# A change to a kernel

A Trainium2 kernel in raw Bass. Each change is traced through the code before it is run; then its result is given, and at the end why.

## The inputs

From the reference program:

~~~python
kernel_name = 'mk_prb_d1_jaxref_r4_1e4857'
~~~

The reference program's inputs, by name, type and shape:

~~~text
L0_attn_x: float32 [16, 512, 256]
L0_attn_Wk: float32 [256, 256]
L0_attn_bk: float32 [256]
L0_attn_Wq: float32 [256, 256]
L0_attn_bq: float32 [256]
L0_attn_Wv: float32 [256, 256]
L0_attn_bv: float32 [256]
L0_ffn_W_r: float32 [256, 256]
L0_ffn_W_k: float32 [256, 256]
L0_ffn_W_v: float32 [256, 256]
L0_ffn_mu_r: float32 [256]
L0_ffn_mu_k: float32 [256]
~~~

## The kernel

This version passes the check below. Parts that the changes do not touch are left out, as marked.

~~~python
from concourse import mybir
from contextlib import ExitStack
def attention_and_channel_mix_kernel(nc, x, Wk, bk, Wq, bq, Wv, bv, Wr, Wkf, Wvf, mu_r, mu_k, out):
    F32 = mybir.dt.float32
    F32R = mybir.dt.float32r
    ALU = mybir.AluOpType
    ACT = mybir.ActivationFunctionType
    AX = mybir.AxisListType
    B, S, D = x.shape
    P = 128
    NT = S // P
    NC = D // P
    EPS = 1e-5
    UNIT = float(D) ** -0.5
    MASKED = -1e30
    WARM_UP = 6
    PROB_AT = {3: 0, 2: 512, 0: 896, 1: 1024}
    PROB_COLS = 1280
    PROB_GROUPS = ((0, 512), (512, 1024), (1024, 1280))
    PROB_TILES = ((3,), (2, 0), (1,))
    SCORES = {3: (0, 0), 2: (1, 0), 1: (2, 0), 0: (2, 256)}
    SCORE_ORDER = (3, 2, 1, 0)
    XT_BANK = (3, 4)
    KEY_BANK = (5, 6)
    PROB_BANK = (7, 0, 1)
    GATE_BANK = (2, 5)
    T_BANK = (6, 3)
    V_BANK = (4, 2)
    FFN_BANK = (5, 7)
    ATTN_BANK = (3, 6)
    ATTN_ORDER = (3, 2, 1, 0)
    LAST_ATTN_BANK = {3: 6, 2: 3, 1: 4, 0: 2}
    ctx = ExitStack()
    with ctx:
        def sb(name, shape, dt=F32):
            return ctx.enter_context(nc.sbuf_tensor(name, shape, dt))
        def sem(name):
            return ctx.enter_context(nc.semaphore(name))
        x_all = sb("x_all", [P, B, NT, D])
# ... lines 40 to 48 left out
        v_hi = [sb(f"v_hi{n}", [P, NT, D], F32R) for n in range(2)]
        v_lo = [sb(f"v_lo{n}", [P, NT, D], F32R) for n in range(2)]
        probs = sb("probs", [P, PROB_COLS])
        pT_hi, pT_lo = sb("pT_hi", [P, PROB_COLS], F32R), sb("pT_lo", [P, PROB_COLS], F32R)
        relu = sb("relu", [P, NC, S])
        act = sb("act", [P, NC, S])
        act_hi, act_lo = sb("act_hi", [P, NC, S], F32R), sb("act_lo", [P, NC, S], F32R)
        gate = sb("gate", [P, NT, D])
        stats = sb("stats", [P, NT, 6])
        mv = sb("mv", [P, NT, 2])
        var_eps, rstd = sb("var_eps", [P, NT]), sb("rstd", [P, NT])
        neg_mean, shift_x = sb("neg_mean", [P, NT]), sb("shift_x", [P, NT])
        neg_half = sb("neg_half", [P, NT])
        neg_max, row_sum, inv_sum = sb("neg_max", [P, NT]), sb("row_sum", [P, NT]), sb("inv_sum", [P, NT])
        ident = sb("ident", [P, P])
        mask = sb("mask", [P, 2 * P])
        raw = {n: sb(f"raw_{n}", [P, NC, D]) for n in ("q", "k", "v", "kf", "r", "vf")}
        QKV = {"q": 0, "k": 1, "v": 2}
        bias, shift = sb("bias", [P, 3, NC]), sb("shift", [P, 3, NC])
        row_total, neg_mean_w = sb("row_total", [P, 3, NC]), sb("neg_mean_w", [P, 3, NC])
# ... lines 69 to 72 left out
        psum = ctx.enter_context(nc.psum_tensor("psum", [P, 8, 512], F32))
        def tile_of(banks, i):
            return psum[:, banks[i // 2], (i % 2) * D:(i % 2 + 1) * D]
        def attn_tile(b, i):
            return psum[:, LAST_ATTN_BANK[i], 0:D] if b == B - 1 else tile_of(ATTN_BANK, i)
        def by_tile(bank):
            return psum[:, bank, :].rearrange("p (t d) -> p t d", d=D)
        def score_tile(i, cols):
            bank, at = SCORES[i]
            return psum[:, bank, at:at + cols]
        def f32(ap):
            return ap.bitcast(F32)
        x_loaded = [sem(f"x_loaded_{b}") for b in range(B)]
        x0_loaded = [sem(f"x0_loaded_{h}") for h in range(2)]
        y_stored = sem("y_stored")
# ... lines 88 to 95 left out
        xT_copied, x_hi_ready, x_lo_ready = sem("xT_copied"), sem("x_hi_ready"), sem("x_lo_ready")
# ... lines 97 to 99 left out
        t_ready, t_hi_ready, t_lo_ready = sem("t_ready"), sem("t_hi_ready"), sem("t_lo_ready")
        v_ready, v_hi_ready, v_lo_ready = sem("v_ready"), sem("v_hi_ready"), sem("v_lo_ready")
        masked = sem("masked")
        scores_ready, max_ready, exp_ready = sem("scores_ready"), sem("max_ready"), sem("exp_ready")
        pT_ready, pT_hi_ready, pT_lo_ready = sem("pT_ready"), sem("pT_hi_ready"), sem("pT_lo_ready")
        inv_ready = sem("inv_ready")
        attn_ready, attn_added = sem("attn_ready"), sem("attn_added")
        key_ready, relu_ready = sem("key_ready"), sem("relu_ready")
        act_ready, act_hi_ready, act_lo_ready = sem("act_ready"), sem("act_hi_ready"), sem("act_lo_ready")
        gate_ready, tanh_ready = sem("gate_ready"), sem("tanh_ready")
        ffn_ready, ffn_gated = sem("ffn_ready"), sem("ffn_gated")
        ffn_added = sem("ffn_added")
        y_ready = sem("y_ready")
        total_ready, mean_ready, shift_ready = sem("total_ready"), sem("mean_ready"), sem("shift_ready")
        w_shifted = {n: sem(f"w_shifted_{n}") for n in ("q", "k", "v")}
        w_ready, w_hi_ready, w_lo_ready = sem("w_ready"), sem("w_hi_ready"), sem("w_lo_ready")
        w_whole_ready, mix_w_lo_ready = sem("w_whole_ready"), sem("mix_w_lo_ready")
        W_BANK = {"kf": 0, "m": 5, "v": 2, "r": 1, "vf": 7}
        W_AT = {n: i + 1 for i, n in enumerate(W_BANK)}
        ATTN_W_AT = {"m": 1, "v": 2}
        MIX_W_AT = {"kf": 1, "r": 2, "vf": 3}
        W_SCALE = {"m": 1.0, "v": 1.0, "kf": 1.0, "r": 1.0, "vf": 0.5}
        def by_chunk(n):
            return psum[:, W_BANK[n], :].rearrange("p (c o) -> p c o", o=D)
        block = ctx.enter_context(nc.Block())
        x_v = x.rearrange("b (t p) d -> b p t d", p=P)
        out_v = out.rearrange("b (t p) d -> b p t d", p=P)
        @block.sync
        def _(sp):
            for h in range(2):
                sp.dma_start(x_all[:, 0, 2 * h:2 * h + 2, :], x_v[0, :, 2 * h:2 * h + 2, :]).then_inc(x0_loaded[h], 16)
            def load_w(n, w_in):
                sp.dma_start(raw[n][:, :, :], w_in.rearrange("(o p) c -> p o c", p=P)).then_inc(w_loaded[n], 16)
            load_w("kf", Wkf)
            load_w("v", Wv)
            load_w("r", Wr)
            load_w("vf", Wvf)
            def load(b):
                sp.dma_start(x_all[:, b, :, :], x_v[b]).then_inc(x_loaded[b], 16)
            load(1)
            sp.wait_ge(x_loaded[1], 16)
            load(2)
            sp.wait_ge(x_loaded[2], 16)
            for b in range(B - 1):
                if b + 3 < B:
                    load(b + 3)
                sp.wait_ge(y_ready, 2 * b + 2)
                sp.dma_start(out_v[b], x_all[:, b, :, :]).then_inc(y_stored, 16)
            for n, i in enumerate(ATTN_ORDER):
                sp.wait_ge(attn_added, 4 * (B - 1) + n + 1)
                sp.dma_start(out_v[B - 1, :, i, :], x_all[:, B - 1, i, :]).then_inc(y_stored, 16)
            sp.wait_ge(y_stored, 16 * (B - 1 + NT))
        @block.tensor
        def _(pe):
            def three_passes(dst, parts):
                for n, ((s_hi, s_lo), (m_hi, m_lo)) in enumerate(parts):
                    nc.tensor.matmul(dst, s_hi, m_hi, start=(n == 0), stop=False)
                    nc.tensor.matmul(dst, s_hi, m_lo, start=False, stop=False)
                    last = nc.tensor.matmul(dst, s_lo, m_hi, start=False, stop=(n == len(parts) - 1))
                return last
            def halves(hi, lo, c, cols):
                return hi[:, c, cols], lo[:, c, cols]
            def transpose_x(b):
                pe.wait_ge(xn_ready, 4 * b + 4)
                if b > 0:
                    pe.wait_ge(attn_added, 4 * b - 4)
                    pe.wait_ge(v_lo_ready, 2 * b - 1)
                for c in range(NC):
                    for i in range(NT):
                        last = nc.tensor.transpose(psum[:, XT_BANK[c], i * P:(i + 1) * P],
                                                   xn[:, i, c * P:(c + 1) * P], ident[:, :])
                    last.then_inc(xT_ready, 1)
            def project_t(b):
                pe.wait_ge(x_hi_ready, 2 * b + 2)
                pe.wait_ge(x_lo_ready, 2 * b + 2)
                if b == 0:
                    pe.wait_ge(xT_copied, NC)
                else:
                    pe.wait_ge(relu_ready, 2 * b)
                for d in range(NC):
                    three_passes(psum[:, T_BANK[d], :], [
                        (halves(w_hi["m"], w_lo["m"], c, slice(d * P, (d + 1) * P)), halves(x_hi, x_lo, c, slice(0, S)))
                        for c in range(NC)]).then_inc(t_ready, 1)
            def project_v(b):
                for i in range(NT):
                    if i == 2 and b > 0:
                        pe.wait_ge(tanh_ready, 2 * b - 1)
                    last = three_passes(tile_of(V_BANK, i), [
                        (halves(x_hi, x_lo, c, slice(i * P, (i + 1) * P)), halves(w_hi["v"], w_lo["v"], c, slice(0, D)))
                        for c in range(NC)])
                    if i % 2 == 1:
                        last.then_inc(v_ready, 1)
            def transpose_w(n):
                for c in range(NC):
                    for o in range(NC):
                        last = nc.tensor.transpose(psum[:, W_BANK[n], c * D + o * P:c * D + (o + 1) * P],
                                                   raw[n][:, o, c * P:(c + 1) * P], ident[:, :])
                last.then_inc(w_ready, 1)
# ... lines 198 to 200 left out
            pe.wait_ge(consts_ready, 4)
            pe.wait_ge(w_loaded["kf"], 16)
            transpose_w("kf")
            pe.wait_ge(w_shifted["q"], 2)
# ... lines 205 to 213 left out
            for n in ("r", "vf"):
                pe.wait_ge(w_loaded[n], 16)
                transpose_w(n)
            pe.wait_ge(w_lo_ready, ATTN_W_AT["m"])
            project_t(0)
            pe.wait_ge(w_lo_ready, ATTN_W_AT["v"])
            project_v(0)
            def scores(b):
                pe.wait_ge(t_lo_ready, 2 * b + 2)
                for i in SCORE_ORDER:
                    if b == 0 and i > 1:
                        pe.wait_ge(w_whole_ready, 4 - i)
                    if i == 1:
                        pe.wait_ge(v_lo_ready, 2 * b + 2)
                    if i > 0:
                        last = three_passes(score_tile(i, (i + 1) * P), [
                            (halves(x_hi, x_lo, c, slice(i * P, (i + 1) * P)), halves(t_hi, t_lo, c, slice(0, (i + 1) * P)))
                            for c in range(NC)])
                    else:
                        for c in range(NC):
                            last = nc.tensor.matmul(score_tile(0, P), x_first[:, c, :], t_first[:, c, :],
                                                    start=(c == 0), stop=(c == NC - 1))
                    if i != 1:
                        last.then_inc(scores_ready, 1)
            def keys(b):
                if b == 0:
                    pe.wait_ge(mix_w_lo_ready, MIX_W_AT["kf"])
                else:
                    pe.wait_ge(ffn_gated, 2 * b)
                    pe.wait_ge(attn_added, 4 * b)
                pe.wait_ge(mixk_lo_ready, b + 1)
                for o in range(NC):
                    three_passes(psum[:, KEY_BANK[o], :], [
                        (halves(w_hi["kf"], w_lo["kf"], c, slice(o * P, (o + 1) * P)), halves(mixk_hi, mixk_lo, c, slice(0, S)))
                        for c in range(NC)]).then_inc(key_ready, 1)
            def transpose_probs(b):
                if b == 0:
                    pe.wait_ge(w_whole_ready, MIX_W_AT["vf"])
                pe.wait_ge(exp_ready, 4 * b + 4)
                for g, tiles in enumerate(PROB_TILES):
                    for i in tiles:
                        for j in range(i + 1):
                            at = PROB_AT[i] + j * P
                            last = nc.tensor.transpose(psum[:, PROB_BANK[g], at % 512:at % 512 + P],
                                                       probs[:, at:at + P], ident[:, :])
                    last.then_inc(pT_ready, 1)
            def gates(b):
                if b == 0:
                    pe.wait_ge(mix_w_lo_ready, MIX_W_AT["r"])
                pe.wait_ge(mixr_lo_ready, b + 1)
                for i in range(NT):
                    if i == 2:
                        pe.wait_ge(relu_ready, 2 * b + 1)
                    last = three_passes(tile_of(GATE_BANK, i), [
                        (halves(mixr_hi, mixr_lo, c, slice(i * P, (i + 1) * P)), halves(w_hi["r"], w_lo["r"], c, slice(0, D)))
                        for c in range(NC)])
                    if i % 2 == 1:
                        last.then_inc(gate_ready, 1)
            def channel_mix(b):
                if b == 0:
                    pe.wait_ge(mix_w_lo_ready, MIX_W_AT["vf"])
                pe.wait_ge(act_lo_ready, 2 * b + 2)
                pe.wait_ge(tanh_ready, 2 * b + 2)
                for i in range(NT):
                    if i == 2:
                        pe.wait_ge(pT_lo_ready, 3 * b + 1)
                    last = three_passes(tile_of(FFN_BANK, i), [
                        (halves(act_hi, act_lo, c, slice(i * P, (i + 1) * P)), halves(w_hi["vf"], w_lo["vf"], c, slice(0, D)))
                        for c in range(NC)])
                    if i % 2 == 1:
                        last.then_inc(ffn_ready, 1)
            def attention(b):
                pe.wait_ge(pT_lo_ready, 3 * b + 3)
                pe.wait_ge(t_lo_ready, min(2 * b + 4, 2 * B))
                for n, i in enumerate(ATTN_ORDER):
                    last = three_passes(attn_tile(b, i), [
                        ((pT_hi[:, PROB_AT[i] + j * P:PROB_AT[i] + (j + 1) * P], pT_lo[:, PROB_AT[i] + j * P:PROB_AT[i] + (j + 1) * P]),
                         (v_hi[b % 2][:, j, :], v_lo[b % 2][:, j, :])) for j in range(i + 1)])
                    if n % 2 == 1 or b == B - 1:
                        last.then_inc(attn_ready, 1)
            for b in range(B):
                following = b + 1 < B
                scores(b)
                if following:
                    transpose_x(b + 1)
                keys(b)
                transpose_probs(b)
                gates(b)
                if following:
                    project_t(b + 1)
                    project_v(b + 1)
                channel_mix(b)
                attention(b)
        @block.scalar
        def _(sc):
            for n, w_in in (("q", Wq), ("k", Wk)):
                sc.dma_start(raw[n][:, :, :], w_in.rearrange("(o p) c -> p o c", p=P)).then_inc(w_loaded[n], 16)
            sc.preload_act_table(ACT.Exp)
            for n in ("q", "k", "v"):
                sc.wait_ge(w_loaded[n], 16)
                for o in range(NC):
                    nc.scalar.activation(scratch[n][:, o, :], raw[n][:, o, :], ACT.Copy,
                                         accum_out=row_total[:, QKV[n], o:o + 1]).then_inc(total_ready, 1)
            def whole_x(c):
                nc.scalar.activation(x_first[:, c, :], psum[:, XT_BANK[c], 0:P], ACT.Copy, bias=UNIT)
                nc.scalar.activation(xT[:, c, 1:S + 1], psum[:, XT_BANK[c], :], ACT.Copy).then_inc(xT_copied, 1)
            def upper_x(c):
                nc.scalar.activation(x_hi[:, c, :], psum[:, XT_BANK[c], :], ACT.Copy, bias=UNIT).then_inc(x_hi_ready, 1)
            def copy_x(b, c):
                sc.wait_ge(xT_ready, 2 * b + c + 1)
                sc.wait_ge(mixr_ready, b)
                whole_x(c)
                upper_x(c)
            def normalise(b):
                sc.wait_ge(shift_x_ready, b + 1)
                sc.wait_ge(xT_ready, 2 * b)
                for t in range(NT):
                    nc.scalar.activation(xn[:, t, :], x_all[:, b, t, :], ACT.Identity, bias=shift_x[:, t:t + 1],
                                         scale=rstd[:, t:t + 1]).then_inc(xn_ready, 1)
            def upper_mix(b, src, dst, src_ready, dst_ready, taken):
                sc.wait_ge(src_ready, b + 1)
                if b > 0:
                    sc.wait_ge(taken, 2 * b)
                nc.scalar.activation(dst[:, :, :], src[:, :, :], ACT.Copy).then_inc(dst_ready, 1)
            def upper_t(b):
                for d in range(NC):
                    sc.wait_ge(t_ready, 2 * b + d + 1)
                    nc.scalar.activation(t_first[:, d, :], psum[:, T_BANK[d], 0:P], ACT.Copy)
                    nc.scalar.activation(t_hi[:, d, :], psum[:, T_BANK[d], :], ACT.Copy).then_inc(t_hi_ready, 1)
            def upper_v(b):
                for h in range(2):
                    sc.wait_ge(v_ready, 2 * b + h + 1)
                    nc.scalar.activation(v_hi[b % 2][:, 2 * h:2 * h + 2, :], by_tile(V_BANK[h]), ACT.Copy).then_inc(v_hi_ready, 1)
            def upper_w(n):
                sc.wait_ge(w_ready, W_AT[n])
                nc.scalar.activation(w_hi[n][:, :, :], by_chunk(n), ACT.Copy, scale=W_SCALE[n]).then_inc(w_hi_ready, 1)
            def whole_w(n):
                nc.scalar.activation(raw[n][:, :, :], by_chunk(n), ACT.Copy, scale=W_SCALE[n]).then_inc(w_whole_ready, 1)
            upper_w("kf")
            whole_w("kf")
            upper_w("m")
            for c in range(NC):
                sc.wait_ge(xT_ready, c + 1)
                upper_x(c)
            for c in range(NC):
                sc.wait_ge(x_lo_ready, c + 1)
                whole_x(c)
            upper_w("v")
# ... lines 362 to 368 left out
            upper_mix(0, mixr, mixr_hi, mixr_ready, mixr_hi_ready, gate_ready)
            normalise(1)
            def exps(b):
                for n, i in enumerate(SCORE_ORDER):
                    sc.wait_ge(max_ready, 3 * b + min(n, 2) + 1)
                    nc.scalar.activation(probs[:, PROB_AT[i]:PROB_AT[i] + (i + 1) * P], score_tile(i, (i + 1) * P), ACT.Exp,
                                         bias=neg_max[:, i:i + 1], accum_out=row_sum[:, i:i + 1]).then_inc(exp_ready, 1)
            def rectify(b, o):
                sc.wait_ge(key_ready, 2 * b + o + 1)
                if b > 0:
                    sc.wait_ge(act_ready, 2 * b - 1 + o)
                nc.scalar.activation(relu[:, o, :], psum[:, KEY_BANK[o], :], ACT.Relu).then_inc(relu_ready, 1)
            for b in range(B):
                following = b + 1 < B
                exps(b)
                for o in range(NC):
                    rectify(b, o)
                    if following:
                        copy_x(b + 1, o)
                for g, (lo, hi) in enumerate(PROB_GROUPS):
                    sc.wait_ge(pT_ready, 3 * b + g + 1)
                    nc.scalar.activation(pT_hi[:, lo:hi], psum[:, PROB_BANK[g], 0:hi - lo], ACT.Copy).then_inc(pT_hi_ready, 1)
                for o in range(NC):
                    sc.wait_ge(relu_ready, 2 * b + o + 1)
                    nc.scalar.activation(act_hi[:, o, :], relu[:, o, :], ACT.Square).then_inc(act_hi_ready, 1)
                if b > 0:
                    sc.wait_ge(y_ready, 2 * b)
                for h in range(2):
                    sc.wait_ge(gate_ready, 2 * b + h + 1)
                    nc.scalar.activation(gate[:, 2 * h:2 * h + 2, :], by_tile(GATE_BANK[h]), ACT.Tanh, scale=0.5).then_inc(tanh_ready, 1)
                if following:
                    upper_t(b + 1)
                    upper_v(b + 1)
                    upper_mix(b + 1, mixk, mixk_hi, mixk_ready, mixk_hi_ready, key_ready)
                    upper_mix(b + 1, mixr, mixr_hi, mixr_ready, mixr_hi_ready, gate_ready)
                if b + 2 < B:
                    normalise(b + 2)
        @block.vector
        def _(dv):
            def statistics(b):
                for t in range(NT):
                    if b == 0:
                        dv.wait_ge(x0_loaded[t // 2], 16)
                    elif t == 0:
                        dv.wait_ge(x_loaded[b], 16)
                    nc.vector.bn_stats(stats[:, t, :], x_all[:, b, t, :]).then_inc(stats_ready, 1)
                dv.wait_ge(stats_ready, 4 * b + 4)
                if b > 0:
                    dv.wait_ge(shift_x_ready, b)
                for t in range(NT):
                    nc.vector.bn_aggr(mv[:, t, :], stats[:, t, :]).then_inc(mv_ready, 1)
                dv.wait_ge(mv_ready, 4 * b + 4)
                nc.vector.tensor_scalar(neg_mean[:, :], mv[:, :, 0], -1.0, None, ALU.mult)
                nc.vector.tensor_scalar(var_eps[:, :], mv[:, :, 1], EPS, None, ALU.add).then_inc(var_ready, 1)
            def difference(b):
                dv.wait_ge(xT_copied, 2 * b + 2)
                nc.vector.tensor_tensor(diff[:, :, :], xT[:, :, 1:S + 1], xT[:, :, 0:S], ALU.subtract).then_inc(diff_ready, 1)
            def lower_x(b, c, whole):
                dv.wait_ge(x_hi_ready, 2 * b + c + 1)
                nc.vector.scalar_tensor_tensor(out=x_lo[:, c, :], in0=whole, scalar=UNIT, in1=f32(x_hi[:, c, :]),
                                               op0=ALU.add, op1=ALU.subtract).then_inc(x_lo_ready, 1)
            def mix(b, m, dst, ready, lo_ready):
                dv.wait_ge(diff_ready, b + 1)
                if b > 0:
                    dv.wait_ge(lo_ready, b)
                for c in range(NC):
                    last = nc.vector.scalar_tensor_tensor(out=dst[:, c, :], in0=diff[:, c, :], scalar=mu[m][:, c:c + 1],
                                                          in1=xT[:, c, 0:S], op0=ALU.mult, op1=ALU.add)
                last.then_inc(ready, 1)
            def lower_t(b, chunks=range(NC)):
                for d in chunks:
                    dv.wait_ge(t_hi_ready, 2 * b + d + 1)
                    nc.vector.tensor_tensor(t_lo[:, d, :], psum[:, T_BANK[d], :], f32(t_hi[:, d, :]),
                                            ALU.subtract).then_inc(t_lo_ready, 1)
            def lower_v(b):
                for h in range(2):
                    dv.wait_ge(v_hi_ready, 2 * b + h + 1)
                    nc.vector.tensor_tensor(v_lo[b % 2][:, 2 * h:2 * h + 2, :], by_tile(V_BANK[h]),
                                            f32(v_hi[b % 2][:, 2 * h:2 * h + 2, :]), ALU.subtract).then_inc(v_lo_ready, 1)
            def lower_w(n):
                dv.wait_ge(w_hi_ready, W_AT[n])
                nc.vector.tensor_tensor(w_lo[n][:, :, :], by_chunk(n), f32(w_hi[n][:, :, :]),
                                        ALU.subtract).then_inc(w_lo_ready, 1)
# ... lines 452 to 478 left out
            lower_t(0, (0,))
            dv.wait_ge(mu_loaded, 32)
            mix(0, "k", mixk, mixk_ready, mixk_lo_ready)
            lower_t(0, (1,))
            mix(0, "r", mixr, mixr_ready, mixr_lo_ready)
            lower_v(0)
            def maxima(b):
                for n, i in enumerate(SCORE_ORDER):
                    if i > 0:
                        dv.wait_ge(scores_ready, 3 * b + n + 1)
                        bank, at = SCORES[i]
                        diagonal = psum[:, bank, at + i * P:at + (i + (1 if i > 1 else 2)) * P]
                        nc.vector.tensor_tensor(diagonal, diagonal, mask[:, 0:P if i > 1 else 2 * P], ALU.add).then_inc(masked, 1)
                        dv.wait_ge(masked, 3 * b + n + 1)
                    last = nc.vector.tensor_reduce(neg_max[:, i:i + 1], score_tile(i, (i + 1) * P), AX.X, ALU.max,
                                                   negate=True)
                    if i != 1:
                        last.then_inc(max_ready, 1)
            def weigh(b):
                for n, i in enumerate(ATTN_ORDER):
                    dv.wait_ge(attn_ready, 2 * b + (n // 2 if b < B - 1 else n) + 1)
                    nc.vector.scalar_tensor_tensor(out=x_all[:, b, i, :], in0=attn_tile(b, i), scalar=inv_sum[:, i:i + 1],
                                                   in1=x_all[:, b, i, :], op0=ALU.mult, op1=ALU.add).then_inc(attn_added, 1)
            for b in range(B):
                following = b + 1 < B
                maxima(b)
                if b + 2 < B:
                    statistics(b + 2)
                dv.wait_ge(exp_ready, 4 * b + 4)
                nc.vector.reciprocal(inv_sum[:, :], row_sum[:, :]).then_inc(inv_ready, 1)
                if following:
                    for c in range(NC):
                        lower_x(b + 1, c, xT[:, c, 1:S + 1])
                    difference(b + 1)
                for g, (lo, hi) in enumerate(PROB_GROUPS):
                    dv.wait_ge(pT_hi_ready, 3 * b + g + 1)
                    nc.vector.tensor_tensor(pT_lo[:, lo:hi], psum[:, PROB_BANK[g], 0:hi - lo], f32(pT_hi[:, lo:hi]),
                                            ALU.subtract).then_inc(pT_lo_ready, 1)
                if following:
                    mix(b + 1, "k", mixk, mixk_ready, mixk_lo_ready)
                    mix(b + 1, "r", mixr, mixr_ready, mixr_lo_ready)
                    lower_t(b + 1)
                    lower_v(b + 1)
                for h in range(2):
                    two = slice(2 * h, 2 * h + 2)
                    dv.wait_ge(tanh_ready, 2 * b + h + 1)
                    dv.wait_ge(ffn_ready, 2 * b + h + 1)
                    nc.vector.scalar_tensor_tensor(out=gate[:, two, :], in0=gate[:, two, :], scalar=1.0, in1=by_tile(FFN_BANK[h]),
                                                   op0=ALU.add, op1=ALU.mult).then_inc(ffn_gated, 1)
                if not following:
                    for h in range(2):
                        two = slice(2 * h, 2 * h + 2)
                        dv.wait_ge(ffn_gated, 2 * b + h + 1)
                        nc.vector.tensor_tensor(x_all[:, b, two, :], x_all[:, b, two, :], gate[:, two, :],
                                                ALU.add).then_inc(ffn_added, 1)
                    dv.wait_ge(ffn_added, 2)
                dv.wait_ge(inv_ready, b + 1)
                weigh(b)
        @block.gpsimd
        def _(gp):
            def load_bias(n, b_in):
                gp.dma_start(bias[:, QKV[n], :], b_in.rearrange("(o p) -> p o", p=P),
                             allow_slow_non_contiguous=True).then_inc(b_loaded[n], 16)
            gp.memset(probs[:, 0:2 * P], 0.0).then_inc(zeroed, 1)
            gp.memset(neg_half[:, :], -0.5).then_inc(consts_ready, 1)
            gp.memset(xT[:, :, 0:1], 0.0).then_inc(consts_ready, 1)
            load_bias("q", bq)
            load_bias("k", bk)
            load_bias("v", bv)
            for tile in (ident, mask):
                gp.memset(tile[:, :], 0.0).then_inc(zeroed, 1)
            gp.wait_ge(zeroed, 3)
            gp.affine_select(out=ident[:, :], in_=ident[:, :], compare_op=ALU.not_equal, fill=1.0, base=0,
                             pattern=[[-1, P]], channel_multiplier=1).then_inc(consts_ready, 1)
            causal = mask[:, :].rearrange("p (a k) -> p a k", k=P)
            gp.affine_select(out=causal, in_=causal, compare_op=ALU.is_ge, fill=MASKED, base=0,
                             pattern=[[0, 2], [-1, P]], channel_multiplier=1).then_inc(consts_ready, 1)
            def inverse_deviation(b):
                gp.wait_ge(var_ready, b + 1)
                if b > 1:
                    gp.wait_ge(xn_ready, 4 * b)
                nc.gpsimd.tensor_tensor(rstd[:, :], var_eps[:, :], neg_half[:, :], ALU.pow).then_inc(rstd_ready, 1)
                gp.wait_ge(rstd_ready, b + 1)
                nc.gpsimd.tensor_tensor(shift_x[:, :], neg_mean[:, :], rstd[:, :], ALU.mult).then_inc(shift_x_ready, 1)
            def lower(b, whole, hi, lo, hi_ready, lo_ready):
                gp.wait_ge(hi_ready, b + 1)
                nc.gpsimd.tensor_tensor(lo[:, :, :], whole[:, :, :], f32(hi[:, :, :]), ALU.subtract).then_inc(lo_ready, 1)
            inverse_deviation(0)
            for n, m_in in (("k", mu_k), ("r", mu_r)):
                gp.dma_start(mu[n][:, :], m_in.rearrange("(c p) -> p c", p=P), allow_slow_non_contiguous=True).then_inc(mu_loaded, 16)
            def lower_w(n):
                gp.wait_ge(w_whole_ready, MIX_W_AT[n])
                nc.gpsimd.tensor_tensor(w_lo[n][:, :, :], raw[n][:, :, :], f32(w_hi[n][:, :, :]),
                                        ALU.subtract).then_inc(mix_w_lo_ready, 1)
            lower_w("kf")
            for c in range(NC):
                gp.wait_ge(xT_copied, c + 1)
                last = nc.gpsimd.tensor_tensor(diff[:, c, :], xT[:, c, 1:S + 1], xT[:, c, 0:S], ALU.subtract)
            last.then_inc(diff_ready, 1)
            gp.wait_ge(xn_ready, 4)
            inverse_deviation(1)
            lower_w("r")
            lower(0, mixk, mixk_hi, mixk_lo, mixk_hi_ready, mixk_lo_ready)
            lower_w("vf")
            lower(0, mixr, mixr_hi, mixr_lo, mixr_hi_ready, mixr_lo_ready)
            for b in range(B):
                if b + 2 < B:
                    inverse_deviation(b + 2)
                for o in range(NC):
                    gp.wait_ge(relu_ready, 2 * b + o + 1)
                    if b > 0:
                        gp.wait_ge(act_lo_ready, 2 * b - 1 + o)
                    nc.gpsimd.tensor_tensor(act[:, o, :], relu[:, o, :], relu[:, o, :], ALU.mult).then_inc(act_ready, 1)
                for o in range(NC):
                    gp.wait_ge(act_ready, 2 * b + o + 1)
                    gp.wait_ge(act_hi_ready, 2 * b + o + 1)
                    nc.gpsimd.tensor_tensor(act_lo[:, o, :], act[:, o, :], f32(act_hi[:, o, :]),
                                            ALU.subtract).then_inc(act_lo_ready, 1)
                if b + 1 < B:
                    lower(b + 1, mixk, mixk_hi, mixk_lo, mixk_hi_ready, mixk_lo_ready)
                    lower(b + 1, mixr, mixr_hi, mixr_lo, mixr_hi_ready, mixr_lo_ready)
                    for n, h in enumerate((1, 0)):
                        two = slice(2 * h, 2 * h + 2)
                        gp.wait_ge(attn_added, 4 * b + 2 * n + 2)
                        gp.wait_ge(ffn_gated, 2 * b + h + 1)
                        nc.gpsimd.tensor_tensor(x_all[:, b, two, :], x_all[:, b, two, :], gate[:, two, :], ALU.add).then_inc(y_ready, 1)
_INS = ["L0_attn_x", "L0_attn_Wk", "L0_attn_bk", "L0_attn_Wq", "L0_attn_bq", "L0_attn_Wv", "L0_attn_bv",
        "L0_ffn_W_r", "L0_ffn_W_k", "L0_ffn_W_v", "L0_ffn_mu_r", "L0_ffn_mu_k"]
def kernel(**inputs):
    import numpy as _np
    import concourse.bacc as _bacc
    from concourse import mybir as _mybir
    from concourse.bass_utils import run_bass_kernel_spmd as _run
    nc = _bacc.Bacc("TRN2", target_bir_lowering=False, num_devices=1)
    arrays, args = {}, []
    for name in _INS:
        a = _np.ascontiguousarray(inputs[name])
        arrays[f"in_{name}"] = a
        args.append(nc.dram_tensor(f"in_{name}", a.shape, _mybir.dt.from_np(a.dtype), kind="ExternalInput").ap())
    out = nc.dram_tensor("out_0", inputs["L0_attn_x"].shape, _mybir.dt.float32, kind="ExternalOutput").ap()
    attention_and_channel_mix_kernel(nc, *args, out)
    r = _run(nc, [arrays], core_ids=[0])
    return r.results[0]["out_0"]
~~~

## The check

Each version is built for the chip and then run in the instruction-level simulator with its race detector on. The run must end, and the outputs must be finite and agree with the reference within bounds. A version can fail by a data race, a semaphore race, a deadlock, NaN or inf, wrong values, a read of memory that it has not written, or a refusal by the build. The simulator fills memory that was never written with NaN and refuses most reads of bytes that still belong to an earlier tile.

## Change 1, to the kernel above

~~~diff
--- before.py
+++ after.py
@@ -18,18 +18,21 @@
     PROB_COLS = 1280
     PROB_GROUPS = ((0, 512), (512, 1024), (1024, 1280))
     PROB_TILES = ((3,), (2, 0), (1,))
+    SQ = 32
+    NB = P // SQ
+    LOWER_FROM = 768
     SCORES = {3: (0, 0), 2: (1, 0), 1: (2, 0), 0: (2, 256)}
     SCORE_ORDER = (3, 2, 1, 0)
     XT_BANK = (3, 4)
-    KEY_BANK = (5, 6)
-    PROB_BANK = (7, 0, 1)
-    GATE_BANK = (2, 5)
-    T_BANK = (6, 3)
-    V_BANK = (4, 2)
-    FFN_BANK = (5, 7)
-    ATTN_BANK = (3, 6)
+    ATTN_BANK = (5, 6)
+    KEY_BANK = (7, 0)
+    GATE_BANK = (1, 2)
+    T_BANK = (3, 4)
+    V_BANK = (5, 6)
+    FFN_BANK = (1, 7)
     ATTN_ORDER = (3, 2, 1, 0)
-    LAST_ATTN_BANK = {3: 6, 2: 3, 1: 4, 0: 2}
+    PROB_BANK = (3, 4, 5)
+    LAST_ATTN_BANK = {3: 6, 2: 0, 1: 2, 0: 5}
     ctx = ExitStack()
     with ctx:
         def sb(name, shape, dt=F32):
@@ -59,10 +62,15 @@
         var_eps, rstd = sb("var_eps", [P, NT]), sb("rstd", [P, NT])
         neg_mean, shift_x = sb("neg_mean", [P, NT]), sb("shift_x", [P, NT])
         neg_half = sb("neg_half", [P, NT])
-        neg_max, row_sum, inv_sum = sb("neg_max", [P, NT]), sb("row_sum", [P, NT]), sb("inv_sum", [P, NT])
+        neg_max, row_sum = sb("neg_max", [P, NT]), sb("row_sum", [P, NT])
+        inv_sum = [sb(f"inv_sum{n}", [P, NT]) for n in range(2)]
         ident = sb("ident", [P, P])
         mask = sb("mask", [P, 2 * P])
-        raw = {n: sb(f"raw_{n}", [P, NC, D]) for n in ("q", "k", "v", "kf", "r", "vf")}
+        raw_attn, raw_mix = sb("raw_attn", [P, 3, NC, D]), sb("raw_mix", [P, 3, NC, D])
+        raw = {n: raw_attn[:, i, :, :] for i, n in enumerate(("q", "k", "v"))}
+        raw.update({n: raw_mix[:, i, :, :] for i, n in enumerate(("kf", "r", "vf"))})
+        squares = raw_attn[:, :, :, :].rearrange("p n c o -> p (n c o)")[:, 0:PROB_COLS].rearrange("p (n a k) -> p n a k", a=NB, k=SQ)
+        pT = raw_mix[:, :, :, :].rearrange("p n c o -> p (n c o)")[:, 0:PROB_COLS]
         QKV = {"q": 0, "k": 1, "v": 2}
         bias, shift = sb("bias", [P, 3, NC]), sb("shift", [P, 3, NC])
         row_total, neg_mean_w = sb("row_total", [P, 3, NC]), sb("neg_mean_w", [P, 3, NC])
@@ -101,7 +109,9 @@
         v_ready, v_hi_ready, v_lo_ready = sem("v_ready"), sem("v_hi_ready"), sem("v_lo_ready")
         masked = sem("masked")
         scores_ready, max_ready, exp_ready = sem("scores_ready"), sem("max_ready"), sem("exp_ready")
+        squares_moved, pT_made = sem("squares_moved"), sem("pT_made")
         pT_ready, pT_hi_ready, pT_lo_ready = sem("pT_ready"), sem("pT_hi_ready"), sem("pT_lo_ready")
+        pT_rest_ready = sem("pT_rest_ready")
         inv_ready = sem("inv_ready")
         attn_ready, attn_added = sem("attn_ready"), sem("attn_added")
         key_ready, relu_ready = sem("key_ready"), sem("relu_ready")
@@ -140,11 +150,25 @@
             sp.wait_ge(x_loaded[1], 16)
             load(2)
             sp.wait_ge(x_loaded[2], 16)
+            def move_squares(b):
+                sp.wait_ge(exp_ready, 4 * b + 4)
+                if b > 0:
+                    sp.wait_ge(pT_made, b)
+                by_part = probs[:, :].rearrange("p (n g k) -> p n g k", g=NB, k=SQ)
+                for a in range(NB):
+                    for g in range(NB):
+                        sp.dma_start(squares[g * SQ:(g + 1) * SQ, :, a, :],
+                                     by_part[a * SQ:(a + 1) * SQ, :, g, :]).then_inc(squares_moved, 16)
+            def store(b):
+                sp.wait_ge(y_ready, 2 * b + 2)
+                sp.dma_start(out_v[b], x_all[:, b, :, :]).then_inc(y_stored, 16)
             for b in range(B - 1):
                 if b + 3 < B:
                     load(b + 3)
-                sp.wait_ge(y_ready, 2 * b + 2)
-                sp.dma_start(out_v[b], x_all[:, b, :, :]).then_inc(y_stored, 16)
+                move_squares(b)
+                if b > 0:
+                    store(b - 1)
+            store(B - 2)
             for n, i in enumerate(ATTN_ORDER):
                 sp.wait_ge(attn_added, 4 * (B - 1) + n + 1)
                 sp.dma_start(out_v[B - 1, :, i, :], x_all[:, B - 1, i, :]).then_inc(y_stored, 16)
@@ -161,29 +185,25 @@
                 return hi[:, c, cols], lo[:, c, cols]
             def transpose_x(b):
                 pe.wait_ge(xn_ready, 4 * b + 4)
-                if b > 0:
-                    pe.wait_ge(attn_added, 4 * b - 4)
-                    pe.wait_ge(v_lo_ready, 2 * b - 1)
                 for c in range(NC):
                     for i in range(NT):
                         last = nc.tensor.transpose(psum[:, XT_BANK[c], i * P:(i + 1) * P],
                                                    xn[:, i, c * P:(c + 1) * P], ident[:, :])
                     last.then_inc(xT_ready, 1)
             def project_t(b):
+                pe.wait_ge(xT_copied, 2 * b + 2)
                 pe.wait_ge(x_hi_ready, 2 * b + 2)
                 pe.wait_ge(x_lo_ready, 2 * b + 2)
-                if b == 0:
-                    pe.wait_ge(xT_copied, NC)
-                else:
-                    pe.wait_ge(relu_ready, 2 * b)
                 for d in range(NC):
                     three_passes(psum[:, T_BANK[d], :], [
                         (halves(w_hi["m"], w_lo["m"], c, slice(d * P, (d + 1) * P)), halves(x_hi, x_lo, c, slice(0, S)))
                         for c in range(NC)]).then_inc(t_ready, 1)
             def project_v(b):
+                if b == 0:
+                    pe.wait_ge(w_lo_ready, ATTN_W_AT["m"])
+                elif b > 1:
+                    pe.wait_ge(attn_added, 4 * b - 4)
                 for i in range(NT):
-                    if i == 2 and b > 0:
-                        pe.wait_ge(tanh_ready, 2 * b - 1)
                     last = three_passes(tile_of(V_BANK, i), [
                         (halves(x_hi, x_lo, c, slice(i * P, (i + 1) * P)), halves(w_hi["v"], w_lo["v"], c, slice(0, D)))
                         for c in range(NC)])
@@ -223,8 +243,11 @@
                 for i in SCORE_ORDER:
                     if b == 0 and i > 1:
                         pe.wait_ge(w_whole_ready, 4 - i)
-                    if i == 1:
-                        pe.wait_ge(v_lo_ready, 2 * b + 2)
+                    if b == 0 and i == 1:
+                        pe.wait_ge(w_lo_ready, ATTN_W_AT["v"])
+                        pe.wait_ge(w_whole_ready, MIX_W_AT["vf"])
+                    if b > 0 and i == 2:
+                        pe.wait_ge(ffn_gated, 2 * b - 1)
                     if i > 0:
                         last = three_passes(score_tile(i, (i + 1) * P), [
                             (halves(x_hi, x_lo, c, slice(i * P, (i + 1) * P)), halves(t_hi, t_lo, c, slice(0, (i + 1) * P)))
@@ -240,16 +263,16 @@
                     pe.wait_ge(mix_w_lo_ready, MIX_W_AT["kf"])
                 else:
                     pe.wait_ge(ffn_gated, 2 * b)
-                    pe.wait_ge(attn_added, 4 * b)
                 pe.wait_ge(mixk_lo_ready, b + 1)
                 for o in range(NC):
+                    if o == 1:
+                        pe.wait_ge(exp_ready, 4 * b + 1)
                     three_passes(psum[:, KEY_BANK[o], :], [
                         (halves(w_hi["kf"], w_lo["kf"], c, slice(o * P, (o + 1) * P)), halves(mixk_hi, mixk_lo, c, slice(0, S)))
                         for c in range(NC)]).then_inc(key_ready, 1)
             def transpose_probs(b):
-                if b == 0:
-                    pe.wait_ge(w_whole_ready, MIX_W_AT["vf"])
                 pe.wait_ge(exp_ready, 4 * b + 4)
+                pe.wait_ge(attn_added, 4 * b)
                 for g, tiles in enumerate(PROB_TILES):
                     for i in tiles:
                         for j in range(i + 1):
@@ -261,9 +284,8 @@
                 if b == 0:
                     pe.wait_ge(mix_w_lo_ready, MIX_W_AT["r"])
                 pe.wait_ge(mixr_lo_ready, b + 1)
+                pe.wait_ge(exp_ready, 4 * b + 4)
                 for i in range(NT):
-                    if i == 2:
-                        pe.wait_ge(relu_ready, 2 * b + 1)
                     last = three_passes(tile_of(GATE_BANK, i), [
                         (halves(mixr_hi, mixr_lo, c, slice(i * P, (i + 1) * P)), halves(w_hi["r"], w_lo["r"], c, slice(0, D)))
                         for c in range(NC)])
@@ -274,17 +296,20 @@
                     pe.wait_ge(mix_w_lo_ready, MIX_W_AT["vf"])
                 pe.wait_ge(act_lo_ready, 2 * b + 2)
                 pe.wait_ge(tanh_ready, 2 * b + 2)
+                pe.wait_ge(relu_ready, 2 * b + 2)
                 for i in range(NT):
-                    if i == 2:
-                        pe.wait_ge(pT_lo_ready, 3 * b + 1)
                     last = three_passes(tile_of(FFN_BANK, i), [
                         (halves(act_hi, act_lo, c, slice(i * P, (i + 1) * P)), halves(w_hi["vf"], w_lo["vf"], c, slice(0, D)))
                         for c in range(NC)])
                     if i % 2 == 1:
                         last.then_inc(ffn_ready, 1)
             def attention(b):
-                pe.wait_ge(pT_lo_ready, 3 * b + 3)
-                pe.wait_ge(t_lo_ready, min(2 * b + 4, 2 * B))
+                if b < B - 1:
+                    pe.wait_ge(pT_lo_ready, b + 1)
+                    pe.wait_ge(pT_rest_ready, b + 1)
+                else:
+                    pe.wait_ge(pT_lo_ready, b + 3)
+                pe.wait_ge(v_lo_ready, min(2 * b + 4, 2 * B))
                 for n, i in enumerate(ATTN_ORDER):
                     last = three_passes(attn_tile(b, i), [
                         ((pT_hi[:, PROB_AT[i] + j * P:PROB_AT[i] + (j + 1) * P], pT_lo[:, PROB_AT[i] + j * P:PROB_AT[i] + (j + 1) * P]),
@@ -296,14 +321,17 @@
                 scores(b)
                 if following:
                     transpose_x(b + 1)
+                if b > 0:
+                    attention(b - 1)
                 keys(b)
-                transpose_probs(b)
+                if not following:
+                    transpose_probs(b)
                 gates(b)
                 if following:
                     project_t(b + 1)
                     project_v(b + 1)
                 channel_mix(b)
-                attention(b)
+            attention(B - 1)
         @block.scalar
         def _(sc):
             for n, w_in in (("q", Wq), ("k", Wk)):
@@ -369,6 +397,8 @@
             upper_mix(0, mixr, mixr_hi, mixr_ready, mixr_hi_ready, gate_ready)
             normalise(1)
             def exps(b):
+                if b > 0:
+                    sc.wait_ge(squares_moved, 16 * NB * NB * b)
                 for n, i in enumerate(SCORE_ORDER):
                     sc.wait_ge(max_ready, 3 * b + min(n, 2) + 1)
                     nc.scalar.activation(probs[:, PROB_AT[i]:PROB_AT[i] + (i + 1) * P], score_tile(i, (i + 1) * P), ACT.Exp,
@@ -381,28 +411,34 @@
             for b in range(B):
                 following = b + 1 < B
                 exps(b)
+                if following:
+                    for o in range(NC):
+                        copy_x(b + 1, o)
                 for o in range(NC):
                     rectify(b, o)
-                    if following:
-                        copy_x(b + 1, o)
-                for g, (lo, hi) in enumerate(PROB_GROUPS):
-                    sc.wait_ge(pT_ready, 3 * b + g + 1)
-                    nc.scalar.activation(pT_hi[:, lo:hi], psum[:, PROB_BANK[g], 0:hi - lo], ACT.Copy).then_inc(pT_hi_ready, 1)
                 for o in range(NC):
                     sc.wait_ge(relu_ready, 2 * b + o + 1)
                     nc.scalar.activation(act_hi[:, o, :], relu[:, o, :], ACT.Square).then_inc(act_hi_ready, 1)
+                if not following:
+                    for g, (lo, hi) in enumerate(PROB_GROUPS):
+                        sc.wait_ge(pT_ready, g + 1)
+                        nc.scalar.activation(pT_hi[:, lo:hi], psum[:, PROB_BANK[g], 0:hi - lo], ACT.Copy).then_inc(pT_hi_ready, 1)
                 if b > 0:
                     sc.wait_ge(y_ready, 2 * b)
                 for h in range(2):
                     sc.wait_ge(gate_ready, 2 * b + h + 1)
                     nc.scalar.activation(gate[:, 2 * h:2 * h + 2, :], by_tile(GATE_BANK[h]), ACT.Tanh, scale=0.5).then_inc(tanh_ready, 1)
                 if following:
-                    upper_t(b + 1)
-                    upper_v(b + 1)
                     upper_mix(b + 1, mixk, mixk_hi, mixk_ready, mixk_hi_ready, key_ready)
                     upper_mix(b + 1, mixr, mixr_hi, mixr_ready, mixr_hi_ready, gate_ready)
-                if b + 2 < B:
-                    normalise(b + 2)
+                    upper_t(b + 1)
+                    if b + 2 < B:
+                        normalise(b + 2)
+                    upper_v(b + 1)
+                    sc.wait_ge(pT_made, b + 1)
+                    if b > 0:
+                        sc.wait_ge(attn_ready, 2 * b)
+                    nc.scalar.activation(pT_hi[:, :], pT[:, :], ACT.Copy).then_inc(pT_hi_ready, 1)
         @block.vector
         def _(dv):
             def statistics(b):
@@ -494,46 +530,60 @@
                                                    negate=True)
                     if i != 1:
                         last.then_inc(max_ready, 1)
+            def transpose_squares(b):
+                dv.wait_ge(squares_moved, 16 * NB * NB * (b + 1))
+                if b == 0:
+                    dv.wait_ge(mix_w_lo_ready, MIX_W_AT["vf"])
+                else:
+                    dv.wait_ge(pT_hi_ready, b)
+                    dv.wait_ge(pT_rest_ready, b)
+                nc.vector.transpose(pT[:, :], squares[:, :, :, :]).then_inc(pT_made, 1)
             def weigh(b):
+                dv.wait_ge(inv_ready, b + 1)
                 for n, i in enumerate(ATTN_ORDER):
                     dv.wait_ge(attn_ready, 2 * b + (n // 2 if b < B - 1 else n) + 1)
-                    nc.vector.scalar_tensor_tensor(out=x_all[:, b, i, :], in0=attn_tile(b, i), scalar=inv_sum[:, i:i + 1],
+                    nc.vector.scalar_tensor_tensor(out=x_all[:, b, i, :], in0=attn_tile(b, i), scalar=inv_sum[b % 2][:, i:i + 1],
                                                    in1=x_all[:, b, i, :], op0=ALU.mult, op1=ALU.add).then_inc(attn_added, 1)
             for b in range(B):
                 following = b + 1 < B
                 maxima(b)
-                if b + 2 < B:
-                    statistics(b + 2)
                 dv.wait_ge(exp_ready, 4 * b + 4)
-                nc.vector.reciprocal(inv_sum[:, :], row_sum[:, :]).then_inc(inv_ready, 1)
+                nc.vector.reciprocal(inv_sum[b % 2][:, :], row_sum[:, :]).then_inc(inv_ready, 1)
                 if following:
                     for c in range(NC):
                         lower_x(b + 1, c, xT[:, c, 1:S + 1])
+                if b > 0:
+                    weigh(b - 1)
+                if following:
                     difference(b + 1)
-                for g, (lo, hi) in enumerate(PROB_GROUPS):
-                    dv.wait_ge(pT_hi_ready, 3 * b + g + 1)
-                    nc.vector.tensor_tensor(pT_lo[:, lo:hi], psum[:, PROB_BANK[g], 0:hi - lo], f32(pT_hi[:, lo:hi]),
-                                            ALU.subtract).then_inc(pT_lo_ready, 1)
-                if following:
                     mix(b + 1, "k", mixk, mixk_ready, mixk_lo_ready)
                     mix(b + 1, "r", mixr, mixr_ready, mixr_lo_ready)
+                    if b + 2 < B:
+                        statistics(b + 2)
                     lower_t(b + 1)
+                    transpose_squares(b)
                     lower_v(b + 1)
+                    dv.wait_ge(pT_hi_ready, b + 1)
+                    nc.vector.tensor_tensor(pT_lo[:, 0:LOWER_FROM], pT[:, 0:LOWER_FROM], f32(pT_hi[:, 0:LOWER_FROM]),
+                                            ALU.subtract).then_inc(pT_lo_ready, 1)
+                else:
+                    for g, (lo, hi) in enumerate(PROB_GROUPS):
+                        dv.wait_ge(pT_hi_ready, B + g)
+                        nc.vector.tensor_tensor(pT_lo[:, lo:hi], psum[:, PROB_BANK[g], 0:hi - lo], f32(pT_hi[:, lo:hi]),
+                                                ALU.subtract).then_inc(pT_lo_ready, 1)
                 for h in range(2):
                     two = slice(2 * h, 2 * h + 2)
                     dv.wait_ge(tanh_ready, 2 * b + h + 1)
                     dv.wait_ge(ffn_ready, 2 * b + h + 1)
                     nc.vector.scalar_tensor_tensor(out=gate[:, two, :], in0=gate[:, two, :], scalar=1.0, in1=by_tile(FFN_BANK[h]),
                                                    op0=ALU.add, op1=ALU.mult).then_inc(ffn_gated, 1)
-                if not following:
-                    for h in range(2):
-                        two = slice(2 * h, 2 * h + 2)
-                        dv.wait_ge(ffn_gated, 2 * b + h + 1)
-                        nc.vector.tensor_tensor(x_all[:, b, two, :], x_all[:, b, two, :], gate[:, two, :],
-                                                ALU.add).then_inc(ffn_added, 1)
-                    dv.wait_ge(ffn_added, 2)
-                dv.wait_ge(inv_ready, b + 1)
-                weigh(b)
+            for h in range(2):
+                two = slice(2 * h, 2 * h + 2)
+                dv.wait_ge(ffn_gated, 2 * B - 1 + h)
+                nc.vector.tensor_tensor(x_all[:, B - 1, two, :], x_all[:, B - 1, two, :], gate[:, two, :],
+                                        ALU.add).then_inc(ffn_added, 1)
+            dv.wait_ge(ffn_added, 2)
+            weigh(B - 1)
         @block.gpsimd
         def _(gp):
             def load_bias(n, b_in):
@@ -581,9 +631,20 @@
             lower(0, mixk, mixk_hi, mixk_lo, mixk_hi_ready, mixk_lo_ready)
             lower_w("vf")
             lower(0, mixr, mixr_hi, mixr_lo, mixr_hi_ready, mixr_lo_ready)
+            def add_channel_mix(b):
+                for n, h in enumerate((1, 0)):
+                    two = slice(2 * h, 2 * h + 2)
+                    gp.wait_ge(attn_added, 4 * b + 2 * n + 2)
+                    gp.wait_ge(ffn_gated, 2 * b + h + 1)
+                    nc.gpsimd.tensor_tensor(x_all[:, b, two, :], x_all[:, b, two, :], gate[:, two, :], ALU.add).then_inc(y_ready, 1)
             for b in range(B):
-                if b + 2 < B:
-                    inverse_deviation(b + 2)
+                if b > 0:
+                    gp.wait_ge(pT_hi_ready, b)
+                    if b > 1:
+                        gp.wait_ge(attn_ready, 2 * b - 2)
+                    nc.gpsimd.tensor_tensor(pT_lo[:, LOWER_FROM:PROB_COLS], pT[:, LOWER_FROM:PROB_COLS],
+                                            f32(pT_hi[:, LOWER_FROM:PROB_COLS]), ALU.subtract).then_inc(pT_rest_ready, 1)
+                    add_channel_mix(b - 1)
                 for o in range(NC):
                     gp.wait_ge(relu_ready, 2 * b + o + 1)
                     if b > 0:
@@ -594,14 +655,11 @@
                     gp.wait_ge(act_hi_ready, 2 * b + o + 1)
                     nc.gpsimd.tensor_tensor(act_lo[:, o, :], act[:, o, :], f32(act_hi[:, o, :]),
                                             ALU.subtract).then_inc(act_lo_ready, 1)
+                if b + 2 < B:
+                    inverse_deviation(b + 2)
                 if b + 1 < B:
                     lower(b + 1, mixk, mixk_hi, mixk_lo, mixk_hi_ready, mixk_lo_ready)
                     lower(b + 1, mixr, mixr_hi, mixr_lo, mixr_hi_ready, mixr_lo_ready)
-                    for n, h in enumerate((1, 0)):
-                        two = slice(2 * h, 2 * h + 2)
-                        gp.wait_ge(attn_added, 4 * b + 2 * n + 2)
-                        gp.wait_ge(ffn_gated, 2 * b + h + 1)
-                        nc.gpsimd.tensor_tensor(x_all[:, b, two, :], x_all[:, b, two, :], gate[:, two, :], ALU.add).then_inc(y_ready, 1)
 _INS = ["L0_attn_x", "L0_attn_Wk", "L0_attn_bk", "L0_attn_Wq", "L0_attn_bq", "L0_attn_Wv", "L0_attn_bv",
         "L0_ffn_W_r", "L0_ffn_W_k", "L0_ffn_W_v", "L0_ffn_mu_r", "L0_ffn_mu_k"]
 def kernel(**inputs):
~~~

### Trace

1. Hunks in order.
- Bank constants are redrawn: KEY (7,0), GATE (1,2), T (3,4), V and ATTN (5,6), FFN (1,7), PROB (3,4,5), LAST_ATTN 6,0,2,5.
- `inv_sum` is split in two. `raw` becomes views of `raw_attn` and `raw_mix`, and `squares` and `pT` overlay them with 1280 columns.
- New semaphores: `squares_moved`, `pT_made`, `pT_rest_ready`.
- SP gains `move_squares` (16 DMAs) and stores one batch later.
- PE waits are changed. `attention(b-1)` moves into iteration b, and `transpose_probs` stays only for the last batch.
- ACT does `copy_x` before `rectify`, and copies `pT` to `pT_hi` late.
- DVE gains `transpose_squares`; `weigh` comes one iteration later.
- Pool lowers columns 768:1280 of `pT` and adds the channel mix one iteration later.

2. Data movement. `squares[g*SQ.., n, a, :]` receives `probs[a*SQ.., n, g, :]`, with n = 0..9 and 10·4·32 = 1280 columns. A 32×32 block transpose gives pT[32g+j, 128n+32a+i] = squares[32g+i, n, a, j] = probs[32a+i, 128n+32g+j]. That is the full transpose of each 128 block. The VectorE page of the Trainium skill says this transpose works in 32×32 blocks into SBUF, which is what the quadrant DMAs prepare for. The input view has four dims and the output two, with equal counts and contiguous bytes. Whether the builder wants equal shapes is not shown, so this is a remaining risk.

3. Are all bytes of `probs` written before the DMA? The exp ranges are 0:512, 512:896, 896:1024 and 1024:1280, and SP waits `exp_ready` 4b+4. Each DMA adds 16, so a batch adds 256. DVE waits 256(b+1), a full total, and the next batch's DMAs start after `pT_made` b+1. ACT's `exps(b)` waits 256b, and batch b's DMAs need `exp_ready` 4b+4, which comes after that wait. No partial count satisfies any wait.

4. Overlays. `move_squares(0)` overwrites `raw_attn`. `exp_ready` 4 needs scores from t, which need `m`, and the i = 1 score waits `w_lo_ready` for v. The printed readers of raw q, k, v precede those. `pT` overwrites `raw_mix`: readers are the PE transposes and Pool `lower_w`, and DVE waits `mix_w_lo_ready` 3. For b > 0, `pT` readers are ACT (`pT_hi_ready` b), Pool (`pT_rest_ready` b) and DVE itself, whose earlier subtraction is covered by its own waits on `masked` in `maxima(b)`. Partly left out: lines 452 to 478 and 205 to 213 could hold further readers.

5. PSUM banks at b = 0. `project_t(0)` on 3,4 waits `xT_copied` 2 and `x_lo_ready` 2, covering ACT and DVE. `project_v(0)` on 5,6 waits the lowering of `m` in bank 5. Scores on 0,1,2 wait `w_whole_ready` 1 (kf), 2 (r), and then `w_lo_ready` 2 for v. Bank 7 for keys is covered by `w_whole_ready` 3. Key bank 0 waits `exp_ready` 1, the exp of tile 3. `transpose_x(1)` on 3,4 follows the wait for `t_lo_ready` 2 in `scores(0)`.

6. `project_v(1)` has neither the b == 0 nor the b > 1 wait. Does anything order `lower_v(0)`, reading banks 5,6, before it? `project_t(1)` waits `x_lo_ready` 4. DVE issues those after `maxima(0)`, which is after `lower_v(0)`, in one strict FIFO; `lower_v` itself waits `v_hi_ready`, so ACT's read is earlier too. The missing wait is covered.

7. Middle trip, b = 2.
- `scores(2)`: bank 0 held key half 1 of batch 1, and `relu_ready` 4 was awaited in `channel_mix(1)`. Bank 1 held FFN half 0, closed by `ffn_gated` 3. Bank 2 held the gate, closed by `tanh_ready` 4.
- `attention(1)` on 5,6: `v_lo_ready` 6 frees V(2), and `attn_added` 4 awaited by `project_v(2)` frees attention(0).
- `keys(2)`: bank 7 is closed by `ffn_gated` 4, bank 0 by `exp_ready` 9.
- `gates(2)` on 1,2 waits `exp_ready` 12. `channel_mix(2)` waits tanh for bank 1 and relu for bank 7.
- `project_v(3)` waits `attn_added` 8, the end of `weigh(1)`.
- `upper_v(3)` overwrites `v_hi[1]`, read by `attention(1)`; `v_ready` 7 comes from matmuls after it, and the TensorE page of the Trainium skill states that matmuls complete in program order.

8. Shared SBUF buffers. `pT_hi` for batch 2 waits `attn_ready` 4, the end of `attention(1)`; DVE's `pT_lo` follows `pT_hi_ready`, and so does Pool's. `gate` is rewritten after `y_ready` 2b, which counts the adds of batches 0 to b-1. `row_sum` is rewritten after `max_ready` of the next batch, issued after the reciprocal. `inv_sum[b % 2]` is rewritten two batches later, after `weigh`. `xT` and `x_hi` are rewritten after `mixr_ready` and `xT_ready`. `var_eps` is guarded by `shift_x_ready`.

9. Is there a wait cycle in iteration b?
- DVE `weigh(b-1)` needs `attention(b-1)`, placed before `keys(b)`, which needs `pT_lo_ready` b (DVE iteration b-1) and `pT_rest_ready` b (first Pool action of iteration b, needing ACT's `pT_hi_ready` b from iteration b-1).
- Pool's add needs `attn_added` 4b and `ffn_gated` 2b, both available.
- ACT tanh needs that add.
- `normalise(b+2)` needs Pool `inverse_deviation(b+2)`, after act of batch b and DVE `statistics(b+2)`, which sits before `lower_t`.
- `upper_v(b+1)` then needs `project_v(b+1)`, needing `attn_added` 4b.
- DVE's FFN gating needs `channel_mix(b)`, whose inputs are relu, act and tanh, all ahead.
- SP's `store(b-1)` needs `y_ready` 2b, from Pool iteration b, and holds back the next trip's `load(b+4)` and `move_squares(b+1)`.
No cycle appears.

10. Last trip, b = B-1. `attention(B-2)` waits `v_lo_ready` min(2B, 2B), reached by `lower_v(B-1)`. `transpose_probs` waits `attn_added` 4(B-1), which frees bank 5; banks 3,4 are free through `t_lo_ready`. ACT waits `pT_ready` 1,2,3, counted only here. DVE waits `pT_hi_ready` B, B+1, B+2 after B-1 earlier increments. `attention(B-1)` waits `pT_lo_ready` B+2 = (B-1)+3. Its bank 6 is free, bank 0 was the rectified key, bank 2 the gate after tanh, and bank 5 the lowered probabilities. Stores run 0..B-3 in the loop, then B-2, then four tiles: the final count 16(B-1+NT) holds.

11. Operand legality. Pool touches only SBUF (`pT`, `pT_hi`, `pT_lo`). The DMAs are SBUF to SBUF, keep partitions in dim 0 and have contiguous 128-byte runs. SBUF grows only by the second `inv_sum`, whose data is 16 bytes per partition.

12. Weighing. No printed access is left unordered and the counts match. The riskiest new accesses are `project_v(1)` into banks 5,6, closed by `pe.wait_ge(x_lo_ready, 2 * b + 2)` in `project_t(1)`, and the DVE transpose with its differently shaped views. The forecast is a pass, with residual risk in that builder check and in the left-out start-up lines.

Verdict before the run: it passes the check (chance of passing: 80 in 100).

### Result

The version passed the check. It also gave the right result on a Trainium2 chip.

## Why change 1 passed

A near version was refused by the build:

~~~text
AssertionError: ran out of SBUF while allocating tensor w_lo_kf (dt.float32r[128, 2, 256]); need 2048B, have 736B (base=228608, top=229344)
  line 673, in kernel: attention_and_channel_mix_kernel(nc, *args, out)
  line 78, in attention_and_channel_mix_kernel: w_lo = {n: sb(f"w_lo_{n}", [P, NC, D], F32R) for n in ("m", "v", "kf", "r", "vf")}
  line 39, in sb: return ctx.enter_context(nc.sbuf_tensor(name, shape, dt))
~~~

From that version to this one:

~~~diff
--- before.py
+++ after.py
@@ -53,6 +53,4 @@
         v_lo = [sb(f"v_lo{n}", [P, NT, D], F32R) for n in range(2)]
         probs = sb("probs", [P, PROB_COLS])
-        squares = sb("squares", [P, PROB_COLS // P, NB, SQ])
-        pT = sb("pT", [P, PROB_COLS])
         pT_hi, pT_lo = sb("pT_hi", [P, PROB_COLS], F32R), sb("pT_lo", [P, PROB_COLS], F32R)
         relu = sb("relu", [P, NC, S])
@@ -69,5 +67,9 @@
         ident = sb("ident", [P, P])
         mask = sb("mask", [P, 2 * P])
-        raw = {n: sb(f"raw_{n}", [P, NC, D]) for n in ("q", "k", "v", "kf", "r", "vf")}
+        raw_attn, raw_mix = sb("raw_attn", [P, 3, NC, D]), sb("raw_mix", [P, 3, NC, D])
+        raw = {n: raw_attn[:, i, :, :] for i, n in enumerate(("q", "k", "v"))}
+        raw.update({n: raw_mix[:, i, :, :] for i, n in enumerate(("kf", "r", "vf"))})
+        squares = raw_attn[:, :, :, :].rearrange("p n c o -> p (n c o)")[:, 0:PROB_COLS].rearrange("p (n a k) -> p n a k", a=NB, k=SQ)
+        pT = raw_mix[:, :, :, :].rearrange("p n c o -> p (n c o)")[:, 0:PROB_COLS]
         QKV = {"q": 0, "k": 1, "v": 2}
         bias, shift = sb("bias", [P, 3, NC]), sb("shift", [P, 3, NC])
@@ -531,5 +533,7 @@
             def transpose_squares(b):
                 dv.wait_ge(squares_moved, 16 * NB * NB * (b + 1))
-                if b > 0:
+                if b == 0:
+                    dv.wait_ge(mix_w_lo_ready, MIX_W_AT["vf"])
+                else:
                     dv.wait_ge(pT_hi_ready, b)
                     dv.wait_ge(pT_rest_ready, b)
~~~

The easiest place to break was space. The near version allocated `squares` and `pT` as their own tensors, 1280 · 4 = 5120 B each per partition, 10240 B together. Its build stopped at `w_lo_kf`: "need 2048B, have 736B". With `r` and `vf` still to come, the three `w_lo` tensors not yet placed needed 6144 B.

This version makes both names views of `raw_attn` and `raw_mix`. Each of these holds 3 · 2 · 256 · 4 = 6144 B, so 5120 B fit, and the six raw weights still take 12288 B. By that count at most 10976 B are free at `w_lo_kf` and 4832 B after `w_lo_vf`, before anything allocated later. The rule, that every tensor must fit below the builder's top, comes from the message.

Sharing bytes creates a write-after-read duty. `pT` covers weights that Pool reads in `lower_w`; `dv.wait_ge(mix_w_lo_ready, MIX_W_AT["vf"])` holds the first transpose until three increments. Without it, `gates(0)` orders it only after Pool's later `lower(0, mixr, ...)`. By the skill's GPSIMD page each core starts the next instruction once its share of the last is done, so the full completion of that later `lower` would imply that `lower_w("vf")` had finished too; the added wait states the order directly instead of leaving it to that chain. The variant without it was not run. `squares` follows `exp_ready` 4, behind scores that need `w_lo_ready` for "v"; the start-up readers left out cannot be checked.

The trace in hindsight. Step 4 decided it: it found both overlays and the wait on `mix_w_lo_ready` 3. Step 11 counted the data of the second `inv_sum` rightly at 16 B, but did not note how little room there is; the near version's message shows that. Step 4 rested partly on left-out lines 452 to 478 and 205 to 213. Step 2's doubt, whether the build takes a four-dim input and a two-dim output in `nc.vector.transpose`, is settled by the build, the simulator and the correct chip result. Those runs also showed no fault from the left-out readers, though a passing run proves no ordering on the chip.

To carry over. When a change lays new buffers over staging tensors to save SBUF, add up the bytes that separate buffers would need, and find for each overlay the wait that covers the last reader of the old contents.
